# A change to a kernel

A Trainium2 kernel in raw Bass. Each change is traced through the code before it is run; then its result is given, and at the end why.

## The inputs

From the reference program:

~~~python
kernel_name = 'mk_prb_d1_jaxref_r8_2d1c0c'
~~~

The reference program's inputs, by name, type and shape:

~~~text
L0_attn_x: float32 [32, 256, 128]
L0_attn_wq: float32 [16, 128, 8]
L0_attn_bq: float32 [16, 1, 8]
L0_attn_wk: float32 [16, 128, 8]
L0_attn_bk: float32 [16, 1, 8]
L0_attn_wv: float32 [16, 128, 8]
L0_attn_bv: float32 [16, 1, 8]
L0_attn_wo: float32 [128, 128]
L0_attn_bo: float32 [128]
L0_ffn_W_r: float32 [128, 128]
L0_ffn_W_k: float32 [128, 128]
L0_ffn_W_v: float32 [128, 128]
L0_ffn_mu_r: float32 [128]
L0_ffn_mu_k: float32 [128]
~~~

## The kernel

This version passes the check below. Lines that stand in the diff are not repeated here, as marked.

~~~python
from contextlib import ExitStack
import concourse.bass as bass
from concourse import mybir
F32 = mybir.dt.float32
BF16 = mybir.dt.bfloat16
ALU = mybir.AluOpType
ACT = mybir.ActivationFunctionType
AX_X = mybir.AxisListType.X
P = 128
B, S, D = 32, 256, 128
H = 16
E = D // H
ST = S // P
SCALE = float(E) ** -0.5
EPS = 1e-5
G = 4
NG = H // G
VW = 32
Q_PARTS = "hhhmlm"
K_PARTS = "mlhhhm"
TERMS = len(Q_PARTS)
KS = TERMS * E
RG = P // 2
KZ = P - 3
Q_SLOTS = {"h": (0, 3, 1), "m": (3, 6, 2), "l": (4, 5, 1)}
K_SLOTS = {"h": (2, 5, 1), "m": (0, 6, 5), "l": (1, 2, 1)}
HALF = H // 2
PR = HALF // 2
W_Q, W_K, W_V, W_O, W_R, W_KK, W_VV = range(7)
C_BQ, C_BK, C_BV, C_MUR, C_MUK = range(5)
T_FIRST, T_LAST = -3, B
LOOP = (2, 14)
def rows_of(u):
    return u // HALF, (u % HALF) // 2, u % 2
def split_attention_ffn_kernel(nc, x, weights, columns, bo, out):
    assert all(Q_PARTS[i] == p for p, s in Q_SLOTS.items() for i in range(*s))
    assert all(K_PARTS[i] == p for p, s in K_SLOTS.items() for i in range(*s))
    spill = nc.dram_tensor("spill", [2, 2, TERMS, P, S], BF16, kind="Internal").ap()
    with ExitStack() as ctx:
        def sb(name, shape, dt=F32):
            return ctx.enter_context(nc.sbuf_tensor(name, shape, dt))
        def psum(name, shape, dt=F32):
            return ctx.enter_context(nc.psum_tensor(name, shape, dt))
        def sem(name):
            return ctx.enter_context(nc.semaphore(name))
        w = sb("w", [P, 7, D])
        col = sb("col", [P, 5])
        bo_all = sb("bo_all", [P, D])
        ident = sb("ident", [P, P])
        ident16 = sb("ident16", [P, P], BF16)
        x_in = [sb(f"x_in{i}", [P, ST, D]) for i in range(2)]
        stats = sb("stats", [P, ST, 6])
        moments = sb("moments", [P, ST, 2])
        var_eps = sb("var_eps", [P, ST])
        minus_half = sb("minus_half", [P, ST])
        rstd = sb("rstd", [P, ST])
        xn = sb("xn", [P, ST, D])
        xn_t = [sb(f"xn_t{i}", [P, 1 + S]) for i in range(2)]
        qk = sb("qk", [P, 2, S])
        qk_h = sb("qk_h", [P, 2, S], BF16)
        qk_rest = sb("qk_rest", [P, 2, S])
        qk_m = sb("qk_m", [P, 2, S], BF16)
        qk_l = sb("qk_l", [P, 2, S], BF16)
        ops = [sb(f"ops{i}", [P, 2, 3, PR, S], BF16) for i in range(2)]
        neg_max = [sb(f"neg_max{i}", [P, ST, 2, PR]) for i in range(2)]
        max_rest = [sb(f"max_rest{i}", [P, ST, 2, PR]) for i in range(2)]
        zeros = sb("zeros", [P, ST, 2, PR])
        max_parts = [sb(f"max_parts{i}", [P, ST, 2, 3, PR], BF16) for i in range(2)]
        shift = [sb(f"shift{i}", [2 * 3 * PR, S], BF16) for i in range(2)]
        probs = [sb(f"probs{i}", [P, G, ST, S]) for i in range(2)]
        val = [sb(f"val{i}", [P, ST, H, VW]) for i in range(2)]
        mixed = [sb(f"mixed{i}", [P, G // 2, S]) for i in range(2)]
        inv_den = sb("inv_den", [P, 2, ST, 2 * G])
        att = sb("att", [P, ST, 2, 2 * G, E])
        att_t = sb("att_t", [P, S])
        dx = sb("dx", [P, S])
        mixed_x = [sb(f"mixed_x{i}", [P, 2, S]) for i in range(2)]
        gate = sb("gate", [P, ST * D])
# ... lines 79 to 85 stand in the diff
        bank_exp = [psum(f"bank_exp{i}", [P, ST, S]) for i in range(2)]
        bank_val = [psum(f"bank_val{i}", [P, 2, S]) for i in range(2)]
# ... lines 88 to 93 stand in the diff
        xn_done, xn_t_psum, xn_t_done = sem("xn_done"), sem("xn_t_psum"), sem("xn_t_done")
        qk_psum, qk_done = sem("qk_psum"), sem("qk_done")
        h_done, rest1_done, m_done, l_done = sem("h_done"), sem("rest1_done"), sem("m_done"), sem("l_done")
        spill_done = sem("spill_done")
        ops_in = [sem(f"ops_in{i}") for i in range(2)]
        max_scores = [sem(f"max_scores{u}") for u in range(H)]
        max_done = [sem(f"max_done{u}") for u in range(H)]
        max_h = [sem(f"max_h{i}") for i in range(2)]
        max_rest1 = [sem(f"max_rest1_{i}") for i in range(2)]
        max_m = [sem(f"max_m{i}") for i in range(2)]
        max_split = [sem(f"max_split{i}") for i in range(2)]
        shift_psum = [sem(f"shift_psum{i}") for i in range(2)]
        shift_done = [sem(f"shift_done{i}") for i in range(2)]
        shift_in = [sem(f"shift_in{i}") for i in range(2)]
        exp_scores = [sem(f"exp_scores{u}") for u in range(H)]
        exp_done = [sem(f"exp_done{u}") for u in range(H)]
        val_psum, val_done = sem("val_psum"), sem("val_done")
        mix_psum = [sem(f"mix_psum{g}") for g in range(NG)]
        mixed_done = [sem(f"mixed_done{i}") for i in range(2)]
        tokens_psum = [sem(f"tokens_psum{i}") for i in range(2)]
        inv_done = [sem(f"inv_done{i}") for i in range(2)]
        att_done = [sem(f"att_done{i}") for i in range(2)]
        att_t_psum, att_t_done, wo_psum = sem("att_t_psum"), sem("att_t_done"), sem("wo_psum")
        dx_done, mu_dx_done, mix_tokens_done = sem("dx_done"), sem("mu_dx_done"), sem("mix_tokens_done")
        gate_psum, act_r_done, gate_done = sem("gate_psum"), sem("act_r_done"), sem("gate_done")
        act_sq_done, ffn_psum, ffn_done = sem("act_sq_done"), sem("ffn_psum"), sem("ffn_done")
        x_bo_done, rest_done, y_done = sem("x_bo_done"), sem("rest_done"), sem("y_done")
        out_done = [sem(f"out_done{i}") for i in range(2)]
        N_WEIGHT_DMAS = 3
        def after(eng, semaphore, count):
            if not isinstance(count, int) or count > 0:
                eng.wait_ge(semaphore, count)
        def steps(eng, step, transfers=()):
            def straight(t):
                def n(d):
                    return min(t + d + 1, B)
                step(t, t % 2, n, lambda d, m: 16 * m * n(d), lambda d: 16 * min((t + d) // 2 + 1, B // 2),
                     lambda d: 0 <= t + d < B)
            for t in range(T_FIRST, 2 * LOOP[0]):
                straight(t)
            with eng.Fori(*LOOP) as k:
                done = {j: eng.compute_val(k * 2 + (j + 1)) for j in range(-2, 5)}
                transferred = {(j, m): eng.compute_val(k * (32 * m) + 16 * m * (j + 1))
                               for m in transfers for j in range(-1, 4)}
                pair = {j: eng.compute_val(k * 16 + 16 * (j + 1)) for j in range(-2, 3)}
                for c in range(2):
                    step(k * 2 + c, c, lambda d, c=c: done[c + d], lambda d, m, c=c: transferred[c + d, m],
                         lambda d, c=c: pair[(c + d) // 2], lambda d: True)
            for t in range(2 * LOOP[1], T_LAST + 1):
                straight(t)
        x_dram = x.rearrange("b (n p) d -> b p n d", p=P)
        out_dram = out.rearrange("b (n p) d -> b p n d", p=P)
        block = ctx.enter_context(nc.Block())
        @block.sync
        def _(sp):
            def load_x(b, parity):
                return sp.dma_start(x_in[parity][:, :, :], x_dram[b]).then_inc(x_in_done[parity], 16)
            load_x(0, 0)
            sp.dma_start(w[:, :, :], weights).then_inc(weights_in, 16)
            sp.dma_start(col[:, :], columns).then_inc(weights_in, 16)
            sp.dma_start(bo_all[:, :], bo.partition_broadcast(P)).then_inc(weights_in, 16)
            load_x(1, 1)
            def load_ops(half, p, spilled, before):
                after(sp, spill_done, spilled)
                after(sp, ops_in[half], before)
                for r in range(2):
                    src = spill[p].rearrange("a s (e g pr) c -> g (s e) a (pr c)", e=E, pr=PR)[2 * half + r]
                    sp.dma_start(ops[p][RG * r:RG * r + KS, half, r:3:2 - r],
                                 src).then_inc(ops_in[half], 16)
            def load_shift(half, p, count, before):
                after(sp, shift_done[half], count)
                after(sp, shift_in[half], before)
# ... lines 166 to 200 stand in the diff
                    sp.dma_start(out_dram[t - 1], y[1 - p][:, :].rearrange("p (n d) -> p n d", n=ST)).then_inc(
                        out_done[1 - p], 16)
            steps(sp, step, (2, 6))
            for i in range(2):
                sp.wait_ge(out_done[i], 16 * (B // 2))
        @block.gpsimd
        def _(pool):
            nc.gpsimd.memset(ident[:, :], 0.0).then_inc(ident_zero, 1)
            pool.wait_ge(ident_zero, 1)
            nc.gpsimd.affine_select(out=ident[:, :], in_=ident[:, :], compare_op=ALU.not_equal, fill=1.0, base=0,
                                    pattern=[[-1, P]], channel_multiplier=1).then_inc(ident_made, 1)
            pool.wait_ge(weights_in, 16 * N_WEIGHT_DMAS)
            pool.wait_ge(consts_made, 1)
            def split_max(half, count, before):
                m, zero = neg_max[half], zeros[:, :, :, :]
                part = [max_parts[half][:, :, :, j, :] for j in range(3)]
                last_unit = HALF * (half + 1) - 2
                after(pool, max_done[last_unit], count)
                after(pool, shift_psum[half], before)
                nc.gpsimd.tensor_tensor(part[0], m[:, :, :, :], zero, ALU.add).then_inc(max_h[half], 1)
                pool.wait_ge(max_h[half], count)
                nc.gpsimd.tensor_tensor(max_rest[half][:, :, :, :], m[:, :, :, :], part[0],
                                        ALU.subtract).then_inc(max_rest1[half], 1)
                pool.wait_ge(max_rest1[half], count)
                nc.gpsimd.tensor_tensor(part[1], max_rest[half][:, :, :, :], zero, ALU.add).then_inc(max_m[half], 1)
                pool.wait_ge(max_m[half], count)
                nc.gpsimd.tensor_tensor(part[2], max_rest[half][:, :, :, :], part[1],
                                        ALU.subtract).then_inc(max_split[half], 1)
# ... lines 229 to 240 stand in the diff
                    pool.wait_ge(xn_t_done, n(2))
                    after(pool, mu_dx_done, n(1))
                    nc.gpsimd.tensor_tensor(dx[:, :], cur, prev, ALU.subtract).then_inc(dx_done, 1)
                    pool.wait_ge(dx_done, n(2))
                    after(pool, gate_psum, n(0))
                    nc.gpsimd.tensor_tensor(mix[:, :, :], dx[:, :].unsqueeze(1).broadcast_to([P, 2, S]),
                                            col[:, C_MUR:C_MUK + 1].unsqueeze(2).broadcast_to([P, 2, S]),
                                            ALU.mult).then_inc(mu_dx_done, 1)
                    pool.wait_ge(mu_dx_done, n(2))
                    nc.gpsimd.tensor_tensor(mix[:, :, :], mix[:, :, :], prev.unsqueeze(1).broadcast_to([P, 2, S]),
                                            ALU.add).then_inc(mix_tokens_done, 1)
                if live(2):
                    pool.wait_ge(h_done, n(2))
                    after(pool, l_done, n(1))
# ... lines 255 to 260 stand in the diff
                    nc.gpsimd.tensor_tensor(act_sq[:, :], act_r[:, :], act_r[:, :], ALU.mult).then_inc(act_sq_done, 1)
                    split_max(0, n(1), n(0))
                if live(2):
                    pool.wait_ge(m_done, n(2))
# ... lines 265 to 279 stand in the diff
        def _(act):
            act.wait_ge(weights_in, 16 * N_WEIGHT_DMAS)
            act.wait_ge(consts_made, 1)
            def move_mixed(i, count, before):
                act.wait_ge(mix_psum[2 * i + 1], count)
                after(act, tokens_psum[i], before)
                nc.scalar.copy(mixed[i][:, :, :], bank_val[i][:, :, :]).then_inc(mixed_done[i], 1)
            def move_shift(half, count, before):
                act.wait_ge(shift_psum[half], count)
                after(act, shift_in[half], before)
                nc.scalar.copy(shift[half][:, :], misc[1][0:2 * 3 * PR, 0:S // 2].bitcast(BF16)).then_inc(
                    shift_done[half], 1)
            def step(t, p, n, moved, paired, live):
                for u in range(H):
                    if live(0):
                        g = u // G
                        act.wait_ge(exp_scores[u], n(0))
                        if u % G == 0:
# ... lines 298 to 313 stand in the diff
                            after(act, rest1_done, n(1))
                            for a in range(2):
                                last = nc.scalar.activation(qk[:, a, :], misc[0][:, a * S:(a + 1) * S], ACT.Identity,
                                                            bias=col[:, C_BQ + a:C_BQ + a + 1])
                            last.then_inc(qk_done, 1)
                    if u == 6 and live(1):
                        act.wait_ge(gate_psum, n(1))
                        after(act, ffn_done, n(0))
# ... lines 322 to 362 stand in the diff
                nc.vector.reciprocal(inv_den[:, i], den).then_inc(inv_done[i], 1)
            def tokens_scale(i, count, before):
                dve.wait_ge(inv_done[i], count)
                after(dve, att_t_psum, before)
                num = misc[i][:, :].rearrange("p (n k w) -> p n k w", n=ST, w=VW)[:, :, :, 0:E]
                nc.vector.tensor_tensor(att[:, :, i], num,
                                        inv_den[:, i].unsqueeze(3).broadcast_to([P, ST, 2 * G, E]),
# ... lines 370 to 376 stand in the diff
                        hf, pr, r = rows_of(v)
                        dve.wait_ge(max_scores[v], n(1))
                        if u % HALF == 0:
# ... lines 380 to 431 stand in the diff
                        nc.vector.scalar_tensor_tensor(out=ffn[:, :], in0=gate[:, :], scalar=1.0,
                                                       in1=misc[1][:, 0:ST * D], op0=ALU.add,
                                                       op1=ALU.mult).then_inc(ffn_done, 1)
# ... lines 435 to 442 stand in the diff
                    if g == 0:
                        pe.wait_ge(val_done, t_count)
                    if g % 2 == 0:
                        after(pe, mixed_done[g // 2], before)
                for j in range(G):
                    last = nc.tensor.matmul(bank_val[g // 2][VW * j:VW * (j + 1), g % 2, :],
                                            val[parity][:, i, G * g + j, :], probs[g % 2][:, j, i, :],
                                            start=(i == 0), stop=(i == ST - 1))
                if i == ST - 1:
                    last.then_inc(mix_psum[g], 1)
            def tokens(i, count):
                pe.wait_ge(mixed_done[i], count)
                for st in range(ST):
                    for g in range(2):
                        k = st * 2 + g
# ... lines 458 to 465 stand in the diff
                                               max_parts[half][:, st].rearrange("p r j k -> p (r j k)"),
                                               ident16[:, :])
                last.then_inc(shift_psum[half], 1)
            def step(t, p, n, moved, paired, live):
                for u in range(H):
                    v = u ^ 1
                    if live(0):
                        if u % HALF == 0:
                            pe.wait_ge(shift_in[u // HALF], moved(0, 2))
                        after(pe, exp_done[(u - 2) % H], n(0) if u >= 2 else n(-1))
                    if live(1):
                        if u % HALF == 0:
                            pe.wait_ge(ops_in[u // HALF], moved(1, 2))
                        after(pe, max_done[(v - 2) % H], n(1) if v >= 2 else n(0))
                    for i in range(ST):
                        if live(0):
                            hf, pr, r = rows_of(u)
                            q, k = (ops[p][:, hf, slot, pr, :] for slot in (r, 2))
                            last = nc.tensor.matmul(bank_exp[u % 2][:, i, :], k[:, i * P:(i + 1) * P], q,
                                                    start=True, stop=True)
                            if i == ST - 1:
                                last.then_inc(exp_scores[u], 1)
                        if live(1):
                            hf, pr, r = rows_of(v)
                            q, k = (ops[1 - p][0:KZ, hf, slot, pr, :] for slot in (r, 2))
                            last = nc.tensor.matmul(bank_max[v % 2][:, i, :], q[:, i * P:(i + 1) * P], k,
                                                    start=True, stop=True)
                            if i == ST - 1:
# ... lines 494 to 511 stand in the diff
                            nc.tensor.matmul(misc[1][:, i * D:(i + 1) * D], mixed_x[1 - p][:, 0, i * P:(i + 1) * P],
# ... lines 513 to 581 stand in the diff
    import numpy as np
    import concourse.bacc as bacc
    from concourse.bass_utils import run_bass_kernel_spmd
    def by_rows(a):
        return a.reshape(2, PR, 2, -1, E).transpose(3, 4, 0, 2, 1).reshape(-1, D)
    def by_heads(a):
        return a.transpose(1, 0, 2).reshape(-1, D)
    weights = np.stack([by_rows(np.asarray(L0_attn_wq)), by_rows(np.asarray(L0_attn_wk)),
                        by_heads(np.asarray(L0_attn_wv)), np.asarray(L0_attn_wo).T, np.asarray(L0_ffn_W_r).T,
                        np.asarray(L0_ffn_W_k).T, np.asarray(L0_ffn_W_v).T], axis=1)
    columns = np.stack([by_rows(np.asarray(L0_attn_bq))[0], by_rows(np.asarray(L0_attn_bk))[0],
                        by_heads(np.asarray(L0_attn_bv))[0], np.asarray(L0_ffn_mu_r), np.asarray(L0_ffn_mu_k)], axis=1)
    arrays = {"x": np.asarray(L0_attn_x), "weights": weights, "columns": columns, "bo": np.asarray(L0_attn_bo)}
    arrays = {name: np.ascontiguousarray(a) for name, a in arrays.items()}
    nc = bacc.Bacc("TRN2", target_bir_lowering=False, num_devices=1)
    args = [nc.dram_tensor(name, a.shape, mybir.dt.from_np(a.dtype), kind="ExternalInput").ap()
            for name, a in arrays.items()]
    args.append(nc.dram_tensor("y_out", (B, S, D), F32, kind="ExternalOutput").ap())
    split_attention_ffn_kernel(nc, *args)
    r = run_bass_kernel_spmd(nc, [arrays], core_ids=[0])
    return r.results[0]["y_out"]
~~~

## The check

Each version is built for the chip and then run in the instruction-level simulator with its race detector on. The run must end, and the outputs must be finite and agree with the reference within bounds. A version can fail by a data race, a semaphore race, a deadlock, NaN or inf, wrong values, a read of memory that it has not written, or a refusal by the build. The simulator fills memory that was never written with NaN and refuses most reads of bytes that still belong to an earlier tile.

## Change 1, to the kernel above

~~~diff
--- before.py
+++ after.py
@@ -79,7 +79,7 @@
         act_r = sb("act_r", [P, S])
         act_sq = sb("act_sq", [P, S])
         ffn = sb("ffn", [P, ST * D])
-        x_bo = sb("x_bo", [P, ST, D])
+        x_bo = [sb(f"x_bo{i}", [P, ST, D]) for i in range(2)]
         rest = [sb(f"rest{i}", [P, ST * D]) for i in range(2)]
         y = [sb(f"y{i}", [P, ST * D]) for i in range(2)]
         bank_max = [psum(f"bank_max{i}", [P, ST, S]) for i in range(2)]
@@ -88,6 +88,7 @@
         misc = [psum(f"misc{i}", [P, 512]) for i in range(2)]
         weights_in = sem("weights_in")
         ident_zero, ident_made, consts_made = sem("ident_zero"), sem("ident_made"), sem("consts_made")
+        ops_made, val_made = sem("ops_made"), sem("val_made")
         x_in_done = [sem(f"x_in_done{i}") for i in range(2)]
         stats_done, moments_done, var_done, rstd_done = (sem("stats_done"), sem("moments_done"), sem("var_done"),
                                                          sem("rstd_done"))
@@ -166,35 +167,36 @@
                 for r in range(2):
                     sp.dma_start(ops[p][KZ:P, half, r],
                                  shift[half][r * 3 * PR:(r + 1) * 3 * PR, :]).then_inc(shift_in[half], 16)
+            def spill_part(p, part, tile, made, n):
+                sp.wait_ge(made, n(2))
+                for a, slots in enumerate((Q_SLOTS[part], K_SLOTS[part])):
+                    dst = spill[p, a, slots[0]:slots[1]:slots[2]].rearrange("s p c -> p s c")
+                    src = tile[:, a, :].unsqueeze(1).broadcast_to([P, len(range(*slots)), S])
+                    sp.dma_start(dst, src).then_inc(spill_done, 16)
             def step(t, p, n, moved, paired, live):
                 if live(1):
                     after(sp, exp_scores[H - 1], n(-1))
-                    if not live(-1):
-                        sp.wait_ge(consts_made, 1)
                     load_ops(1, 1 - p, moved(1, 6), moved(0, 2))
-                if live(3) and (not isinstance(t, int) or t + 3 >= 2):
-                    after(sp, x_bo_done, n(1))
-                    after(sp, xn_done, n(1))
-                    load_x(t + 3, 1 - p)
                 if live(0):
                     load_shift(1, p, n(0), moved(-1, 2))
                 if live(2):
                     after(sp, ops_in[0], moved(0, 2))
                     after(sp, ops_in[1], moved(0, 2))
                     after(sp, spill_done, moved(1, 6))
-                    for part, tile, made in (("h", qk_h, h_done), ("m", qk_m, m_done), ("l", qk_l, l_done)):
-                        sp.wait_ge(made, n(2))
-                        for a, slots in enumerate((Q_SLOTS[part], K_SLOTS[part])):
-                            count = len(range(*slots))
-                            dst = spill[p, a, slots[0]:slots[1]:slots[2]].rearrange("s p c -> p s c")
-                            src = tile[:, a, :].unsqueeze(1).broadcast_to([P, count, S])
-                            sp.dma_start(dst, src).then_inc(spill_done, 16)
+                    spill_part(p, "h", qk_h, h_done, n)
+                    spill_part(p, "m", qk_m, m_done, n)
                 if live(1):
                     load_shift(0, 1 - p, n(1), moved(0, 2))
                 if live(2):
+                    spill_part(p, "l", qk_l, l_done, n)
+                if live(4) and (not isinstance(t, int) or t + 4 >= 2):
+                    after(sp, x_bo_done, n(2))
+                    after(sp, xn_done, n(2))
+                    load_x(t + 4, p)
+                if live(2):
                     after(sp, exp_scores[HALF - 1], n(0))
                     if not live(0):
-                        sp.wait_ge(consts_made, 1)
+                        sp.wait_ge(ops_made, n(2))
                     load_ops(0, p, moved(2, 6), moved(1, 2))
                 if live(-1):
                     sp.wait_ge(y_done, n(-1))
@@ -229,12 +231,6 @@
             def step(t, p, n, moved, paired, live):
                 if live(0):
                     split_max(1, n(0), n(-1))
-                if live(1):
-                    pool.wait_ge(x_in_done[1 - p], paired(1))
-                    after(pool, rest_done, n(0))
-                    nc.gpsimd.tensor_tensor(x_bo[:, :, :], x_in[1 - p][:, :, :],
-                                            bo_all[:, :].unsqueeze(1).broadcast_to([P, ST, D]),
-                                            ALU.add).then_inc(x_bo_done, 1)
                 if live(2):
                     prev, cur = xn_t[p][:, 0:S], xn_t[p][:, 1:1 + S]
                     mix = mixed_x[p]
@@ -255,6 +251,10 @@
                     after(pool, m_done, n(1))
                     nc.gpsimd.tensor_tensor(qk_rest[:, :, :], qk[:, :, :], qk_h[:, :, :],
                                             ALU.subtract).then_inc(rest1_done, 1)
+                if live(3):
+                    pool.wait_ge(var_done, n(3))
+                    after(pool, xn_done, n(2))
+                    nc.gpsimd.tensor_tensor(rstd[:, :], var_eps[:, :], minus_half[:, :], ALU.pow).then_inc(rstd_done, 1)
                 if live(1):
                     pool.wait_ge(act_r_done, n(1))
                     after(pool, ffn_psum, n(0))
@@ -265,15 +265,17 @@
                     after(pool, spill_done, moved(1, 6))
                     nc.gpsimd.tensor_tensor(qk_l[:, :, :], qk_rest[:, :, :], qk_m[:, :, :],
                                             ALU.subtract).then_inc(l_done, 1)
-                if live(3):
-                    pool.wait_ge(var_done, n(3))
-                    after(pool, xn_done, n(2))
-                    nc.gpsimd.tensor_tensor(rstd[:, :], var_eps[:, :], minus_half[:, :], ALU.pow).then_inc(rstd_done, 1)
+                    pool.wait_ge(x_in_done[p], paired(2))
+                    after(pool, rest_done, n(0))
+                    nc.gpsimd.tensor_tensor(x_bo[p][:, :, :], x_in[p][:, :, :],
+                                            bo_all[:, :].unsqueeze(1).broadcast_to([P, ST, D]),
+                                            ALU.add).then_inc(x_bo_done, 1)
                 if live(1):
                     pool.wait_ge(ffn_done, n(1))
                     after(pool, y_done, n(-1))
                     pool.wait_ge(x_bo_done, n(1))
-                    nc.gpsimd.tensor_tensor(rest[1 - p][:, :], ffn[:, :], x_bo[:, :, :].rearrange("p n d -> p (n d)"),
+                    nc.gpsimd.tensor_tensor(rest[1 - p][:, :], ffn[:, :],
+                                            x_bo[1 - p][:, :, :].rearrange("p n d -> p (n d)"),
                                             ALU.add).then_inc(rest_done, 1)
             steps(pool, step, (6,))
         @block.scalar
@@ -298,16 +300,11 @@
                             after(act, mix_psum[(g - 2) % NG], n(0) if g >= 2 else n(-1))
                         nc.scalar.activation(probs[g % 2][:, u % G], bank_exp[u % 2][:, :, :], ACT.Exp,
                                              scale=SCALE).then_inc(exp_done[u], 1)
-                    if u == 0 and live(2):
-                        act.wait_ge(xn_t_psum, n(2))
-                        after(act, val_psum, n(0))
-                        after(act, mix_tokens_done, n(0))
-                        nc.scalar.copy(xn_t[p][:, 1:1 + S], misc[0][:, 0:S]).then_inc(xn_t_done, 1)
-                    if u == 2 and live(-1):
+                    if u == 2 and live(0):
+                        move_shift(1, n(0), moved(-1, 2))
+                    if u == 3 and live(-1):
                         move_mixed(1, n(-1), n(-2))
                     if u == 4:
-                        if live(0):
-                            move_shift(1, n(0), moved(-1, 2))
                         if live(2):
                             act.wait_ge(qk_psum, n(2))
                             after(act, h_done, n(1))
@@ -322,41 +319,48 @@
                         nc.scalar.activation(gate[:, :], misc[1][:, 0:S], ACT.Tanh, scale=0.5).then_inc(gate_done, 1)
                         after(act, act_sq_done, n(0))
                         nc.scalar.activation(act_r[:, :], misc[1][:, S:2 * S], ACT.Relu).then_inc(act_r_done, 1)
+                    if u == 9 and live(1):
+                        move_shift(0, n(1), moved(0, 2))
                     if u == 10 and live(1):
                         act.wait_ge(val_psum, n(1))
+                        if not live(0):
+                            act.wait_ge(val_made, 1)
                         after(act, mix_psum[NG - 1], n(-1))
                         nc.scalar.copy(val[1 - p][:, :, :, 0:E],
                                        misc[0][:, 0:ST * D].rearrange("p (n h e) -> p n h e", n=ST, h=H)).then_inc(
                             val_done, 1)
-                    if u == 11 and live(-1):
+                    if u == 13 and live(-1):
                         act.wait_ge(att_t_psum, n(-1))
                         after(act, wo_psum, n(-2))
                         nc.scalar.activation(att_t[:, :], misc[1][:, 0:S], ACT.Identity,
                                              bias=col[:, C_BV:C_BV + 1]).then_inc(att_t_done, 1)
                     if u == 12:
-                        if live(1):
-                            move_shift(0, n(1), moved(0, 2))
+                        if live(3):
+                            act.wait_ge(xn_t_psum, n(3))
+                            after(act, val_psum, n(1))
+                            after(act, mix_tokens_done, n(1))
+                            nc.scalar.copy(xn_t[1 - p][:, 1:1 + S], misc[0][:, 0:S]).then_inc(xn_t_done, 1)
                         if live(0):
                             move_mixed(0, n(0), n(-1))
             steps(act, step, (2,))
         @block.vector
         def _(dve):
             for i in range(2):
+                nc.vector.memset(xn_t[i][:, 0:1], 0.0)
+            nc.vector.memset(zeros[:, :, :, :], 0.0)
+            nc.vector.memset(minus_half[:, :], -0.5).then_inc(consts_made, 1)
+            def fill_ops(i):
                 nc.vector.memset(ops[i][:, :, 0:2, :, :], 0.0)
                 nc.vector.memset(ops[i][0:96, :, 2, :, :], 0.0)
-                nc.vector.memset(ops[i][96:P, :, 2, :, :], 1.0)
-                nc.vector.memset(val[i][:, :, :, :], 0.0)
-                nc.vector.memset(xn_t[i][:, 0:1], 0.0)
-            nc.vector.memset(zeros[:, :, :, :], 0.0)
-            nc.vector.memset(minus_half[:, :], -0.5)
-            dve.wait_ge(weights_in, 16 * N_WEIGHT_DMAS)
-            nc.vector.tensor_scalar(w[:, W_VV, :], w[:, W_VV, :], 0.5, None, ALU.mult)
-            dve.wait_ge(ident_made, 1)
-            nc.vector.tensor_copy(ident16[:, :], ident[:, :]).then_inc(ident_zero, 1)
-            dve.wait_ge(ident_zero, 2)
-            for i in range(2):
-                last = nc.vector.memset(val[i][:, :, :, E:E + 1], 1.0)
-            last.then_inc(consts_made, 1)
+                nc.vector.memset(ops[i][96:P, :, 2, :, :], 1.0).then_inc(ops_made, 1)
+            def fill_constants():
+                nc.vector.tensor_scalar(w[:, W_VV, :], w[:, W_VV, :], 0.5, None, ALU.mult)
+                nc.vector.tensor_copy(ident16[:, :], ident[:, :]).then_inc(consts_made, 1)
+                for i in range(2):
+                    nc.vector.memset(val[i][:, :, :, 0:E], 0.0)
+                    nc.vector.memset(val[i][:, :, :, E + 1:VW], 0.0)
+                    last = nc.vector.memset(val[i][:, :, :, E:E + 1], 1.0)
+                last.then_inc(val_made, 1)
             def tokens_inverse(i, count):
                 dve.wait_ge(tokens_psum[i], count)
                 den = misc[i][:, :].rearrange("p (n k w) -> p n k w", n=ST, w=VW)[:, :, :, E]
@@ -370,7 +374,7 @@
                                         ALU.mult).then_inc(att_done[i], 1)
             def step(t, p, n, moved, paired, live):
                 for u in range(H):
-                    if u == 8 and live(3):
+                    if u == 5 and live(3):
                         dve.wait_ge(stats_done, n(3))
                     if live(1):
                         v = u ^ 1
@@ -380,52 +384,60 @@
                             after(dve, max_split[hf], n(0))
                         nc.vector.tensor_reduce(out=neg_max[hf][:, :, r, pr], in_=bank_max[v % 2][:, :, :], axis=AX_X,
                                                 op=ALU.max, negate=True).then_inc(max_done[v], 1)
+                    if u == 4 and live(3):
+                        dve.wait_ge(x_in_done[1 - p], paired(3))
+                        for i in range(ST):
+                            last = nc.vector.bn_stats(stats[:, i, :], x_in[1 - p][:, i, :])
+                        last.then_inc(stats_done, 1)
                     if u == 5 and live(2):
                         dve.wait_ge(qk_done, n(2))
                         after(dve, spill_done, moved(1, 6))
                         after(dve, rest1_done, n(1))
                         nc.vector.tensor_copy(qk_h[:, :, :], qk[:, :, :]).then_inc(h_done, 1)
-                    if u == 6 and live(-1):
-                        tokens_inverse(0, n(-1))
+                    if u == 5 and live(3):
+                        for i in range(ST):
+                            last = nc.vector.bn_aggr(moments[:, i, :], stats[:, i, :])
+                        last.then_inc(moments_done, 1)
+                    if u == 6:
+                        if live(3):
+                            dve.wait_ge(moments_done, n(3))
+                            after(dve, rstd_done, n(2))
+                            nc.vector.tensor_scalar(var_eps[:, :], moments[:, :, 1], EPS, None,
+                                                    ALU.add).then_inc(var_done, 1)
+                        if live(-1):
+                            tokens_inverse(0, n(-1))
                     if u == 7 and live(-1):
                         tokens_scale(0, n(-1), n(-2))
                     if u == 8 and live(2):
                         dve.wait_ge(rest1_done, n(2))
                         after(dve, l_done, n(1))
                         nc.vector.tensor_copy(qk_m[:, :, :], qk_rest[:, :, :]).then_inc(m_done, 1)
-                    if u == 7 and live(3):
-                        dve.wait_ge(x_in_done[1 - p], paired(3))
-                        for i in range(ST):
-                            last = nc.vector.bn_stats(stats[:, i, :], x_in[1 - p][:, i, :])
-                        last.then_inc(stats_done, 1)
-                    if u == 8 and live(3):
-                        for i in range(ST):
-                            last = nc.vector.bn_aggr(moments[:, i, :], stats[:, i, :])
-                        last.then_inc(moments_done, 1)
-                    if u == 9:
-                        if live(-1):
-                            tokens_inverse(1, n(-1))
-                        if live(3):
-                            dve.wait_ge(moments_done, n(3))
-                            after(dve, rstd_done, n(2))
-                            nc.vector.tensor_scalar(var_eps[:, :], moments[:, :, 1], EPS, None,
-                                                    ALU.add).then_inc(var_done, 1)
-                    if u == 10 and live(-1):
-                        tokens_scale(1, n(-1), n(-2))
-                    if u == 12 and live(3):
+                    if u == 9 and live(3):
                         dve.wait_ge(rstd_done, n(3))
                         after(dve, xn_t_psum, n(2))
                         for i in range(ST):
                             last = nc.vector.tensor_scalar(xn[:, i, :], x_in[1 - p][:, i, :], moments[:, i, 0:1],
                                                            rstd[:, i:i + 1], ALU.subtract, ALU.mult)
                         last.then_inc(xn_done, 1)
-                    if u == 13 and live(-1):
+                    if u == 10:
+                        if live(-1):
+                            tokens_inverse(1, n(-1))
+                        if live(3) and not live(2):
+                            dve.wait_ge(weights_in, 16 * N_WEIGHT_DMAS)
+                            dve.wait_ge(ident_made, 1)
+                            fill_constants()
+                            fill_ops(0)
+                        elif live(2) and not live(1):
+                            fill_ops(1)
+                    if u == 11 and live(-1):
+                        tokens_scale(1, n(-1), n(-2))
+                    if u == 15 and live(-1):
                         dve.wait_ge(wo_psum, n(-1))
                         dve.wait_ge(rest_done, n(-1))
                         after(dve, out_done[1 - p], paired(-3))
                         nc.vector.tensor_tensor(y[1 - p][:, :], misc[0][:, 0:ST * D], rest[1 - p][:, :],
                                                 ALU.add).then_inc(y_done, 1)
-                    if u == 14 and live(1):
+                    if u == 15 and live(1):
                         dve.wait_ge(ffn_psum, n(1))
                         dve.wait_ge(gate_done, n(1))
                         after(dve, rest_done, n(0))
@@ -435,8 +447,7 @@
             steps(dve, step, (6,))
         @block.tensor
         def _(pe):
-            pe.wait_ge(weights_in, 16 * N_WEIGHT_DMAS)
-            pe.wait_ge(consts_made, 1)
+            pe.wait_ge(ident_made, 1)
             def mix_values(g, i, t_count, before, parity):
                 if i == 0:
                     pe.wait_ge(exp_done[G * g + G - 1], t_count)
@@ -458,8 +469,10 @@
                         last = nc.tensor.transpose(misc[i][:, k * P:(k + 1) * P],
                                                    mixed[i][:, g, st * P:(st + 1) * P], ident[:, :])
                 last.then_inc(tokens_psum[i], 1)
-            def transpose_shift(half, count):
+            def transpose_shift(half, count, live):
                 pe.wait_ge(max_split[half], count)
+                if not live(0):
+                    pe.wait_ge(consts_made, 2)
                 dst = misc[1][0:2 * 3 * PR, 0:S // 2].bitcast(BF16)
                 for st in range(ST):
                     last = nc.tensor.transpose(dst[:, st * P:(st + 1) * P],
@@ -494,18 +507,23 @@
                                 last.then_inc(max_scores[v], 1)
                     if u in (0, 1) and live(-1):
                         mix_values(3, u, n(-1), n(-2), 1 - p)
-                    if u == 3 and live(0):
+                    if u == 2 and live(0):
                         pe.wait_ge(ffn_done, n(0))
-                        transpose_shift(1, n(0))
+                        transpose_shift(1, n(0), live)
                     if u in (2, 3) and live(2):
                         a = u - 2
                         if a == 0:
                             pe.wait_ge(xn_t_done, n(2))
+                            after(pe, y_done, n(-2))
+                            if not live(1):
+                                pe.wait_ge(weights_in, 16 * N_WEIGHT_DMAS)
                         last = nc.tensor.matmul(misc[0][:, a * S:(a + 1) * S], w[:, W_Q + a, :],
                                                 xn_t[p][:, 1:1 + S], start=True, stop=True)
                         if a == 1:
                             last.then_inc(qk_psum, 1)
-                    if u == 4 and live(1):
+                    if u in (4, 7) and live(0):
+                        mix_values(0, (4, 7).index(u), n(0), n(-1), p)
+                    if u == 5 and live(1):
                         pe.wait_ge(mix_tokens_done, n(1))
                         after(pe, shift_done[1], n(0))
                         for i in range(ST):
@@ -513,69 +531,67 @@
                                              w[:, W_R, :], start=True, stop=True)
                         nc.tensor.matmul(misc[1][:, S:2 * S], w[:, W_KK, :], mixed_x[1 - p][:, 1, :],
                                          start=True, stop=True).then_inc(gate_psum, 1)
-                    if u == 5 and live(-1):
+                    if u == 6 and live(-1):
                         after(pe, qk_done, n(2))
                         if not live(2):
                             after(pe, y_done, n(-2))
                         tokens(0, n(-1))
-                    if u in (6, 7) and live(0):
-                        mix_values(0, u - 6, n(0), n(-1), p)
-                    if u == 8 and live(-1):
-                        after(pe, gate_done, n(1))
-                        after(pe, act_r_done, n(1))
+                    if u in (8, 11) and live(0):
+                        mix_values(1, (8, 11).index(u), n(0), n(-1), p)
+                    if u == 9 and live(1):
+                        pe.wait_ge(gate_done, n(1))
+                        pe.wait_ge(act_r_done, n(1))
+                        transpose_shift(0, n(1), live)
+                        after(pe, att_done[0], n(-1))
+                        if not live(-1):
+                            pe.wait_ge(qk_done, n(2))
+                        for i in range(ST):
+                            last = nc.tensor.matmul(misc[0][:, i * D:(i + 1) * D],
+                                                    xn_t[1 - p][:, 1 + i * P:1 + (i + 1) * P], w[:, W_V, :],
+                                                    start=True, stop=True)
+                        last.then_inc(val_psum, 1)
+                    if u == 10 and live(-1):
+                        after(pe, shift_done[0], n(1))
                         if not live(1):
                             after(pe, shift_done[1], n(0))
                             after(pe, att_t_done, n(-2))
                         tokens(1, n(-1))
-                    if u == 9 and live(1):
-                        after(pe, att_done[0], n(-1))
-                        if not live(-1):
-                            pe.wait_ge(qk_done, n(2))
-                        for i in range(ST):
-                            last = nc.tensor.matmul(misc[0][:, i * D:(i + 1) * D],
-                                                    xn_t[1 - p][:, 1 + i * P:1 + (i + 1) * P], w[:, W_V, :],
-                                                    start=True, stop=True)
-                        last.then_inc(val_psum, 1)
-                    if u in (10, 11) and live(0):
-                        mix_values(1, u - 10, n(0), n(-1), p)
-                    if u == 10 and live(-1):
+                    if u == 11 and live(3):
+                        pe.wait_ge(xn_done, n(3))
+                        after(pe, val_done, n(1))
+                        if not live(1):
+                            after(pe, qk_done, n(2))
+                            after(pe, xn_t_done, n(2))
+                        for i in range(ST):
+                            last = nc.tensor.transpose(misc[0][:, i * P:(i + 1) * P], xn[:, i, :], ident[:, :])
+                        last.then_inc(xn_t_psum, 1)
+                    if u in (12, 13) and live(0):
+                        mix_values(2, u - 12, n(0), n(-1), p)
+                    if u == 12 and live(-1):
                         for i in range(2):
                             pe.wait_ge(att_done[i], n(-1))
                         for st in range(ST):
                             last = nc.tensor.transpose(misc[1][:, st * P:(st + 1) * P],
                                                        att[:, st].rearrange("p i k e -> p (i k e)"), ident[:, :])
                         last.then_inc(att_t_psum, 1)
-                    if u == 11 and live(1):
-                        after(pe, att_t_done, n(-1))
-                        if not live(-1):
-                            pe.wait_ge(gate_done, n(1))
-                            pe.wait_ge(act_r_done, n(1))
-                        transpose_shift(0, n(1))
-                    if u == 12 and live(-1):
+                    if u == 14 and live(-1):
                         pe.wait_ge(att_t_done, n(-1))
-                        after(pe, val_done, n(1))
+                        after(pe, xn_t_done, n(3))
+                        if not live(3):
+                            pe.wait_ge(val_done, n(1))
                         for i in range(ST):
                             last = nc.tensor.matmul(misc[0][:, i * D:(i + 1) * D], att_t[:, i * P:(i + 1) * P],
                                                     w[:, W_O, :], start=True, stop=True)
                         last.then_inc(wo_psum, 1)
-                    if u == 13 and live(1):
+                    if u == 15 and live(1):
                         pe.wait_ge(act_sq_done, n(1))
-                        pe.wait_ge(shift_done[0], n(1))
+                        after(pe, att_t_done, n(-1))
+                        if not live(-1):
+                            pe.wait_ge(shift_done[0], n(1))
                         for i in range(ST):
                             last = nc.tensor.matmul(misc[1][:, i * D:(i + 1) * D], act_sq[:, i * P:(i + 1) * P],
                                                     w[:, W_VV, :], start=True, stop=True)
                         last.then_inc(ffn_psum, 1)
-                    if u in (14, 15) and live(0):
-                        mix_values(2, u - 14, n(0), n(-1), p)
-                    if u == 15 and live(3):
-                        pe.wait_ge(xn_done, n(3))
-                        after(pe, y_done, n(-1))
-                        if not live(-1):
-                            after(pe, val_done, n(1))
-                            after(pe, qk_done, n(2))
-                        for i in range(ST):
-                            last = nc.tensor.transpose(misc[0][:, i * P:(i + 1) * P], xn[:, i, :], ident[:, :])
-                        last.then_inc(xn_t_psum, 1)
             steps(pe, step, (2,))
 def kernel(L0_attn_x, L0_attn_wq, L0_attn_bq, L0_attn_wk, L0_attn_bk, L0_attn_wv, L0_attn_bv, L0_attn_wo, L0_attn_bo,
            L0_ffn_W_r, L0_ffn_W_k, L0_ffn_W_v, L0_ffn_mu_r, L0_ffn_mu_k):
~~~

### Trace

1. Hunks in order.
- x_bo becomes two [P, ST, D] tiles; semaphores ops_made and val_made are new.
- SP: spill_part replaces the loop, the "l" spill follows load_shift(0), load_x goes to t+4 into x_in[p], and ops_made replaces consts_made.
- Pool: x_bo moves to live(2) and rstd moves earlier.
- ACT: move_shift(1) u=2, move_mixed(1) u=3, move_shift(0) u=9, val_made wait u=10, xn_t copy u=12 for batch t+3, att_t u=13.
- DVE: setup splits into fill_constants and fill_ops; bn and xn steps move to u=4,5,6,9; y and ffn go to u=15.
- PE: initial wait is ident_made only; the misc[0]/misc[1] users and the mix_values slots move.

2. Are ops filled before SP loads them? fill_ops(0) runs at t=-3, u=10 (`live(3) and not live(2)`), giving ops_made=1; fill_ops(1) at t=-2 gives 2. SP at t=-2 has p=0 and waits ops_made n(2)=1 before load_ops(0, 0). At t=-1, p=1, it waits 2 before load_ops(0, 1). load_ops(1, 0) and load_shift(0, 0) at t=-1 follow the t=-2 wait; load_ops(1, 1) at t=0 follows the t=-1 wait. In the Fori, live is always True, so neither fill recurs.

3. Remaining setup. xn_t column 0, zeros and minus_half precede consts_made=1, which Pool awaits. The val memsets cover columns 0:8, 9:32 and 8, disjoint, so the dropped wait between a full fill and the column of ones is not needed. ACT waits val_made 1 at t=-1 before its first val write, and PE reads val behind val_done.

4. Does PE read w or ident16 too early? W_VV is scaled after DVE waits weights_in; ident16 is copied after ident_made and raises consts_made to 2. transpose_shift(0) at t=-1, u=9 waits 2, ahead of the W_VV matmul at u=15. `pe.wait_ge(weights_in, 16 * N_WEIGHT_DMAS)` at t=-2, u=2 precedes the first W_Q use. The only earlier PE work is the xn transpose, needing ident and ident_made.

5. x_in rotation. At t, load_x(t+4, p) replaces batch t+2. It waits x_bo_done n(2) and xn_done n(2), both t+3, so both last readers have finished; bn_stats precedes xn. At t=-2 batch 2 goes into x_in[0] with counts of 1. At t=27 it loads batch 31; at t=28 live(4) is false. DVE needs batch t+3, loaded at t-1; Pool needs batch t+2, loaded at t-2. paired(3) with c=1 uses pair[2] and n(3) uses done[4]: both keys exist.

6. x_bo[p] for batch t+2 replaces batch t's, whose reader raised rest_done to n(0) at step t-1. rest uses x_bo[1-p], batch t+1, under x_bo_done n(1). The tile adds 1 KiB per partition, small.

7. Bank misc[0], a middle trip t=6.
- qk u=2,3 waits y_done n(-2)=5 and xn_t_done n(2)=9. ACT empties it at u=4.
- tokens(0) u=6 waits qk_done 9; DVE empties it at u=6,7.
- val u=9 waits att_done[0] 6; ACT reads at u=10.
- The xn transpose u=11 waits val_done 8; ACT copies at u=12.
- wo u=14 waits xn_t_done n(3)=10; DVE reads at u=15 and raises y_done to 6, awaited by the next qk.

Edges: at t=-2, u=11 waits qk_done 1 and xn_t_done 1. At t=-1 and 0, val waits qk_done n(2). From t=29, wo adds val_done n(1); from t=30, tokens(0) waits y_done n(-2). No user is left unfenced.

8. Bank misc[1].
- Shift 1 at u=2 waits ffn_done n(0).
- gate u=5 waits shift_done[1] n(0).
- Shift 0 at u=9 waits gate_done and act_r_done n(1).
- tokens(1) u=10 waits shift_done[0] n(1).
- att transpose u=12 waits both att_done.
- ffn u=15 waits att_t_done n(-1), or shift_done[0] at t=-1 and 0.

At t=31 and 32, tokens(1) falls to shift_done[1] n(0) and att_t_done n(-2). Every handover has a semaphore, as the bank rule requires.

9. Can the split of mix_values break an accumulation? Group 0 runs i=0 at u=4 and i=1 at u=7; group 1 shares its bank and quadrants and runs at u=8 and 11. The Trainium skill's PSUM page says a second first_mm clears bits over the bank and quadrant, which hurts only open groups; group 0 is closed by u=7. Groups 2 (u=12,13) and 3 (next u=0,1) also never overlap. ACT's bank_val[0] read waits mix_psum[1], raised at u=11, and group 0 waits mixed_done[0] n(-1) before overwriting.

10. xn_t[1-p] at u=12 receives batch t+3 over t+1. The last readers are val (val_psum n(1), u=9 this step) and Pool's mixing (mix_tokens_done n(1)); qk of t+1 was a step earlier on PE. Closed by the two `after` lines.

11. Small statistics. bn_stats raises stats_done at u=4, awaited at the top of u=5, before bn_aggr; var_eps at u=6 waits moments_done and rstd_done n(2). xn at u=9 waits rstd_done n(3), and rstd is rewritten only after xn_done n(2). rest[1-p] is rewritten after ffn_done n(1) and y_done n(-1); DVE issues y before ffn.

12. Deadlock question: PE stops at u=9 for max_split[0] n(1). Pool needs max_done[6] (DVE u=7, scores issued at PE u=7), h_done (DVE u=5), var_done (DVE u=6) and act_r_done (ACT u=6, fed by PE u=5). All precede PE's stop. DVE u=9 needs scores issued before the stop and Pool's rstd, which now precedes act_sq. ACT u=8 needs mix_psum[0] from PE u=7; ACT u=12 needs mix_psum[1] and xn_t_psum from PE u=11, which needs DVE u=9. PE u=14 needs ACT u=13. DVE u=15 needs wo from u=14 and ffn from u=15.

13. SP order: load_shift(1) needs ACT u=2; h and m need DVE u=5 and 8; load_shift(0) needs ACT u=9; l and load_x need Pool work after split_max(0). PE u=8 needs only load_ops(1) and load_shift(1), issued early. For spill_done, all six increments of 16 still complete before moved(2,6) passes, and the next h transfer follows SP's moved(1,6) wait.

14. The riskiest accesses are the late fill of ops and the shared misc[0]; `sp.wait_ge(ops_made, n(2))` and the xn_t_done/y_done waits close them. No fault was found, so the forecast is a pass, the remaining risk lying in the many moved fences.

Verdict before the run: it passes the check (chance of passing: 88 in 100).

### Result

The version passed the check.

## Why change 1 passed

A near version failed with a data race:

~~~text
RaceCondition: Single-core race (core 0)
WRITE(val0) without proper synchronization with prior op READ(val0) which is PE instruction #3805, but this WRITE is only synchronized with PE instructions through #3800.
Prior Instruction I-4199 :  PE Matmult out=[dt.float32@bank_val0_set+256:[[512, 32], [1, 256]]] in=[dt.float32@probs1_set+256:[[2048, 128], [1, 256]], dt.float32@val0_set+640:[[1024, 128], [1, 32]]] start_tensor_calc=False stop_tensor_calc=True tile_size=(128, 32) tile_position=(0, 0) 
Current Instruction I-2390 : DVE Memset out=[dt.float32@val0_set:[[1024, 128], [32, 32], [1, 8]]] mode=Const constant=0 
~~~

From that version to this one:

~~~diff
--- before.py
+++ after.py
@@ -423,10 +423,10 @@
                         if live(-1):
                             tokens_inverse(1, n(-1))
-                        if not live(2):
+                        if live(3) and not live(2):
                             dve.wait_ge(weights_in, 16 * N_WEIGHT_DMAS)
                             dve.wait_ge(ident_made, 1)
                             fill_constants()
                             fill_ops(0)
-                        elif not live(1):
+                        elif live(2) and not live(1):
                             fill_ops(1)
                     if u == 11 and live(-1):
~~~

The place most likely to break is the setup moved into the stepped loop. It is meant to run once at the head, but `live(d)` is `0 <= t + d < B`, so it is also false past the end. The condition `live(3) and not live(2)` holds only at t=-3, since at t=29 and later `live(3)` is false. Likewise `live(2) and not live(1)` holds only at t=-2. Inside `Fori`, `live` is always True.

The near version had `if not live(2)`, which is also true at t=30, 31 and 32. At t=30, u=10, DVE then reran `fill_constants()`. Its memset of columns `0:E` is the message's `val0_set:[[1024, 128], [32, 32], [1, 8]]`. The message's PE read is at `val0_set+640` = 512 + 128, so i=1 and head 4, which is `mix_values(1, ...)` at u=11 with p=0. Nothing makes DVE wait for it. The trip t=30 is read from the code, not printed in the message. Later damage to values is not run.

The rule is the code's: a write to `val` must be ordered after PE's reads, and the simulator's race detector enforces it. Elsewhere `val_made`, `ops_made` and `consts_made` order each fill before its readers.

On a chip. No chip run of this version is shown, and a pass in the simulator leaves that open.

The trace in hindsight. The forecast was right. Step 2 came nearest to the deciding place: it found the fills at t=-3 and t=-2, then closed with "In the Fori, live is always True, so neither fill recurs", which is true there but leaves the straight trips 28 to 32 untested. Step 14 names the late fill of ops and closes it with `sp.wait_ge(ops_made, n(2))`, a line that orders the first use and does not stop a second fill. The `live(3)` and `live(2)` terms do that. Steps 7 and 8 did run the tail for the PSUM banks, and their counts recount correctly. The pass settles the moved bank fences for the simulator only.

To carry over. When one-time setup moves into a software-pipelined step under a guard such as `not live(d)`, evaluate the guard on the draining trips as well as the filling ones, because a range test is false at both ends.
